# A change to a kernel

A Trainium2 kernel in raw Bass. Each change is traced through the code before it is run; then its result is given, and at the end why.

## The inputs

The reference program's inputs, by name, type and shape:

~~~text
x: float32 [6250, 128]
src: int32 [206250]
dst: int32 [206250]
edge_attr_64: float32 [206250, 64]
edge_weight: float32 [206250]
L0_gnn_Wk: float32 [128, 128]
L0_gnn_bk: float32 [128]
L0_gnn_Wm: float32 [128, 128]
L0_gnn_bm: float32 [128]
L0_gnn_Wq: float32 [128, 128]
L0_gnn_bq: float32 [128]
L0_gnn_W1: float32 [128, 128]
L0_gnn_b1: float32 [128]
L0_gnn_gamma: float32 [128]
L0_gnn_beta: float32 [128]
L0_gnn_W2: float32 [128, 128]
L0_gnn_b2: float32 [128]
L1_gnn_Wq: float32 [128, 128]
L1_gnn_bq: float32 [128]
L1_gnn_Wk: float32 [128, 128]
L1_gnn_bk: float32 [128]
L1_gnn_Wv: float32 [128, 128]
L1_gnn_bv: float32 [128]
L1_gnn_We: float32 [64, 8]
L1_gnn_be: float32 [8]
L1_gnn_Wo: float32 [128, 128]
L1_gnn_bo: float32 [128]
L2_gnn_W: float32 [4, 128, 32]
L2_gnn_a_src: float32 [4, 32, 1]
L2_gnn_a_dst: float32 [4, 32, 1]
L3_gnn_W1: float32 [128, 128]
L3_gnn_b1: float32 [128]
L3_gnn_W2: float32 [128, 128]
L3_gnn_b2: float32 [128]
~~~

## The kernel

This version passes the check below. Parts that the changes do not touch are left out, as marked.

~~~python
from contextlib import ExitStack
import concourse.bass as bass
from concourse import mybir
F32 = mybir.dt.float32
I32 = mybir.dt.int32
I16 = mybir.dt.int16
BF16 = mybir.dt.bfloat16
ALU = mybir.AluOpType
ACT = mybir.ActivationFunctionType
AX = mybir.AxisListType
P = 128
N, D, E = 6250, 128, 206250
EF = 64
# ... lines 14 to 18 left out
T = 1612
EP = P * T
K = 13
IT = T // K
assert EP >= E and T % (2 * K) == 0
PADN = 6271
assert N <= PADN < NPAD
# ... lines 26 to 28 left out
KE = 2 * K
NPAY = EP // (P * KE)
PW = 16
# ... lines 32 to 56 left out
def graph_layers_kernel(nc, A, out):
    with ExitStack() as ctx:
# ... lines 59 to 61 left out
        def S(name):
            if name not in sems:
                sems[name] = ctx.enter_context(nc.semaphore(name))
            return sems[name]
# ... lines 66 to 74 left out
        psR = ctx.enter_context(nc.psum_tensor("psR", [P, 4, 512], F32))
# ... lines 76 to 79 left out
        sum_ps = psR[:, :, :].rearrange("p a b -> p (a b)")
        HEADS_AT = 136 * (K + 1)
        xsb = sb("xsb", [P, NB, D])
        ident = sb("ident", [P, P])
        ones = sb("ones", [P, P])
        before = sb("before", [P, P])
        after = sb("after", [P, P])
# ... lines 87 to 97 left out
        we2 = sb("we2", [P, 16])
        be2 = sb("be2", [1, KE, 8])
# ... lines 100 to 107 left out
        restart = [sb(f"restart{o}", [P, IT, K + 1], BF16) for o in range(2)]
# ... lines 109 to 129 left out
        at = [0]
# ... lines 131 to 134 left out
        def w_view(n):
            a = work[:, at[0]:at[0] + n]
            at[0] += n
            assert at[0] <= WORK
# ... lines 139 to 149 left out
        def spare(a, n):
            assert a + n <= NEAR_K
# ... lines 152 to 155 left out
        attrs = [spare(3456 + b * KE * EF, KE * EF).rearrange("p (t w) -> p t w", w=EF) for b in range(2)]
        attrT = spare(6784, KE // 2 * P).rearrange("p (u r) -> p u r", r=P)
        pay0 = sb("payrow", [P, KE, PW])
        pcol_i = [sb(f"pcol_i{b}", [P, KE], I32) for b in range(2)]
        pcol_f = [sb(f"pcol_f{b}", [P, KE]) for b in range(2)]
# ... lines 161 to 185 left out
        NB2 = IT // 2
        assert NB2 >= NB
# ... lines 188 to 220 left out
        pays = [pay0, hst2[:, :, :].rearrange("p j d -> p (j d)")[:, 0:KE * PW].rearrange("p (t w) -> p t w", w=PW)]
# ... lines 222 to 238 left out
        class Pass:
            def __init__(self, name, H, dh, soft, tabs, tabd, near, W):
# ... lines 241 to 244 left out
                self.made = 3 if near is not None else 2
# ... lines 246 to 251 left out
            def total(self, what):
                half = IT // 2
                exps = IT if self.soft or self is PA else 0
                hold = self.near is not None
                return {"free0": 1 + half, "free1": 1 + half, "prep": 3, "dotted": IT * hold, "steps": self.steps * IT,
                        "near_in0": 16 * half * hold, "near_in1": 16 * half * hold, "made": self.made * IT, "held": IT * hold,
                        "laid": 1 + IT, "carried": 1 + IT, "laid0": half, "laid1": half, "arg": exps, "decay": exps, "scanned": IT,
# ... lines 259 to 264 left out
            def on(self, what, value):
                return self.s(what), value + self.base(what)
        PB = Pass("pB", H0, 0, True, k0_t, q0_t, qxb_t, 12)
# ... lines 268 to 279 left out
        PB.zt, PB.prod = spare(0, D * (K + 1)), spare(1792, K * D).rearrange("p (t f) -> p t f", f=D)
        PB.bv, PB.abig, PB.st = [spare(8448 + i * few, few) for i in range(3)]
        PB.psrow = psrow_src
        PB.steps, PB.needs = 9, [("spread_out", 16 * NN)]
# ... lines 284 to 287 left out
        PB.started = [("spread_out", 16 * NN)]
# ... lines 289 to 297 left out
        def constants_pool(g):
            g.memset(ident[:, :], 0.0).then_inc(S("c_fill"), 1)
            g.memset(before[:, :], 1.0).then_inc(S("c_fill"), 1)
            g.memset(after[:, :], 1.0).then_inc(S("c_fill"), 1)
            g.memset(ones[:, :], 1.0).then_inc(S("consts"), 1)
# ... lines 303 to 309 left out
            g.affine_select(out=ident[:, :], in_=ident[:, :], compare_op=ALU.not_equal, fill=1.0, base=0,
# ... lines 311 to 334 left out
        def dummies_pool(g):
# ... lines 336 to 339 left out
            g.memset(we2[:, :], 0.0).then_inc(S("dummies"), 1)
            g.memset(pay0[:, :, :], 0.0).then_inc(S("dummies"), 1)
            g.memset(half_p[:, :], P / 2 - 1.0).then_inc(S("dummies"), 1)
            for b in range(2):
                g.memset(pcol_i[b][:, :], 0).then_inc(S("dummies"), 1)
                g.memset(pcol_f[b][:, :], 0.0).then_inc(S("dummies"), 1)
# ... lines 346 to 373 left out
        def loads_sp(sp):
# ... lines 375 to 408 left out
            for j in range(2):
                load(we2[j * EF:(j + 1) * EF, j * 8:(j + 1) * 8], A["L1_gnn_We"])
                load(be2[:, j * K:(j + 1) * K, :], row("L1_gnn_be").unsqueeze(1).to_broadcast([1, K, 8]))
# ... lines 412 to 418 left out
            assert n[0] == NLOADS, n[0]
# ... lines 420 to 447 left out
        def flag_pe(pe):
            pe.wait_ge(S("keys_made"), 2)
            nc.tensor.matmul(psC[:, 0:1], ones[:, :], flag_f[:, 0:1], start=True, stop=True).then_inc(S("pe_made"), 1)
# ... lines 451 to 499 left out
        def sort_dve(v, o):
            q = Seq(v, S("sort_steps"), o * SORT_STEPS)
            b = Keys(X if o else keyin[0])
            turn = [0]
# ... lines 504 to 520 left out
            def turned(h):
                v.wait_ge(S("sort_uppers"), o * SORT_TURNS + 2 * turn[0] + h + 1)
            def beside_turn():
                if o or turn[0] < BESIDE_TURN:
                    return
                k = turn[0] - BESIDE_TURN
# ... lines 527 to 553 left out
            for lp in range(1, LOGP + 1):
                beside_turn()
                for h in range(2):
                    turned(h)
                    (flip_signed if lp < LOGP else flip_plain)(turn_half(b.oth, h), turn_half(sum_ps, h), turn_half(uppers, h), lp - 1)
# ... lines 559 to 567 left out
                turn[0] += 1
                beside_turn()
                for y in range(2):
                    turned(y)
                    order([turn_quarter(b.oth, 2 * x + y) for x in range(2)], turn_quarter(sum_ps, y), turn_quarter(uppers, 2 + y))
                b.swap()
                turn[0] += 1
# ... lines 575 to 581 left out
            assert q.k == SORT_STEPS, (q.k, SORT_STEPS)
            assert b.cur is SORTED_AT
# ... lines 584 to 586 left out
        def sort_act(act, o, lp):
            for back in range(2):
                turn = 2 * (lp - 1) + back
                for h in range(2):
                    act.wait_ge(S("sort_turns"), o * SORT_TURNS + 2 * turn + (2 if back and lp == 1 else h + 1))
                    if back:
                        to, a = turn_quarter(uppers, 2 + h), turn_quarter(sum_ps, 2 + h)
                    else:
                        to, a = pairs(turn_half(uppers, h), lp - 1)[1], pairs(turn_half(sum_ps, h), lp - 1)[1]
                    nc.scalar.copy(to, a).then_inc(S("sort_uppers"), 1)
        def sort_pe(pe, o, lp):
            n = sum(range(1, LOGC + 1)) + sum(range(1, lp)) + LOGC * (lp - 1)
            for back in range(2):
                turn = 2 * (lp - 1) + back
                steps = turn_steps[turn]
                n += lp if back else 0
                keys = Y if n % 2 else X
                for h in range(2):
                    pe.wait_ge(S("sort_steps"), o * SORT_STEPS + steps[h])
                    for c in range(C // P):
                        if (c // 4 % 2 if back and lp > 1 else c // 8) == h:
                            ins = nc.tensor.transpose(sum_ps[:, c * P:(c + 1) * P], keys[:, c * P:(c + 1) * P], ident[:, :])
# ... lines 609 to 672 left out
        def proj_turn_pe(pe, nm, g):
            pe.wait_ge(*proj_on(nm, "norm", g + 1))
            pe.wait_ge(*proj_on(nm, "ht", g + 1))
            for j in range(nb(g)):
                ins = nc.tensor.transpose(psA[:, j * P:(j + 1) * P], hst[:, j, :], ident[:, :])
# ... lines 678 to 685 left out
        def proj_act(act, nm, g):
# ... lines 687 to 689 left out
            nc.scalar.copy(hT[:, 1, 0:nb(g) * P], psA[:, 0:nb(g) * P]).then_inc(S("proj_ht"), 1)
# ... lines 691 to 728 left out
        def proj0_sort_act(act):
# ... lines 730 to 733 left out
            for g in range(NG):
# ... lines 735 to 737 left out
                nc.scalar.copy(hT[:, 0, :], psB[:, 3, :]).then_inc(S("ht0"), 1)
# ... lines 739 to 749 left out
                nc.scalar.copy(near_qk[:, :, g * BPG:g * BPG + n, :], psB[:, 0:2, 0:n * D].rearrange("p k (j d) -> p k j d", d=D))
                nc.scalar.copy(tab_m[g % 2][:, 0:n, :], psB[:, 2, 0:n * D].rearrange("p (j d) -> p j d", d=D)).then_inc(S("tab0"), 1)
            for lp in range(len(BEFORE_GROUP) + 1, LOGP + 1):
                sort_act(act, 0, lp)
        def proj0_sort_pe(pe):
            pe.wait_ge(S("act_made"), 2 * NB + 5)
            for g in range(NG):
# ... lines 757 to 759 left out
                for j in range(BPG):
                    ins = nc.tensor.transpose(psB[:, 3, j * P:(j + 1) * P], hst[:, j, :], ident[:, :])
# ... lines 762 to 764 left out
                for k, b in ((0, 1), (1, 0), (2, 2)):
                    nc.tensor.matmul(psB[:, b, :], ones[0:1, :], bcat0[0:1, k * D:(k + 1) * D].unsqueeze(1).to_broadcast([1, BPG, D]), start=True, stop=False)
# ... lines 767 to 803 left out
        def dst_act(act, again):
# ... lines 805 to 816 left out
            did(nc.scalar.copy(seg16[1].bitcast(I16), seg_i))
            did(nc.scalar.copy(segf[1], seg_i))
            do(nc.scalar.copy(head_i[1][:, :], seg_i[:, 0:1]))
# ... lines 820 to 822 left out
            did(nc.scalar.mul(diag2[:, 0, :], ident[:, :], segf[1][:, 0:1]))
            do(nc.scalar.mul(diag2[:, 1, :], ident[:, :], segf[1][:, T - 1:T]))
            act.wait_ge(S("dst_rows"), again + 1)
            do(nc.scalar.copy(end_rows[1][:, :], psB[:, 0, 0:2 * P]))
# ... lines 827 to 832 left out
            did(nc.scalar.copy(nt_i[1][:, 0:NN], nt_q[1][:, 0:NN]))
            assert steps[0] == base + DST_STEPS, steps
        def dst_pe(pe, again):
# ... lines 836 to 838 left out
            nc.tensor.matmul(psB[:, 0, 0:2 * P], ones[:, :], diag2[:, :, :].rearrange("p a b -> p (a b)"), start=True, stop=True).then_inc(S("dst_rows"), 1)
# ... lines 840 to 881 left out
        def src_pe(pe):
            pe.wait_ge(S("tables_made"), 1)
            nc.tensor.matmul(psC[:, 0:2 * P], ones[:, :], diag2[:, :, :].rearrange("p a b -> p (a b)"), start=True, stop=True).then_inc(S("ends_rows"), 1)
# ... lines 885 to 921 left out
        def spread_dst_pool(g_):
            g_.wait_ge(S("zeroed_a"), 16 * (IT // 2))
# ... lines 924 to 941 left out
        def src_dve(v):
# ... lines 943 to 945 left out
            proj0_wait(v)
            masks_dve(v, q, 1)
            v.wait_ge(S("raw_in"), 32)
            for h in range(2):
                c = h * (T - 1)
                q.did(nc.vector.tensor_scalar(ends_i[:, h:h + 1], raw_src[:, c:c + 1], 13, 0x1FFF, ALU.logical_shift_right, ALU.bitwise_and))
            q.wait()
            q.do(nc.vector.tensor_copy(ends_f[:, :], ends_i[:, :]))
            for h in range(2):
                q.did(nc.vector.tensor_scalar(diag2[:, h, :], ident[:, :], ends_f[:, h:h + 1], None, ALU.mult))
            q.wait()
            v.sem_inc(S("tables_made"), 1)
            q.do(nc.vector.tensor_scalar(seg_i, raw_src, 13, 0x1FFF, ALU.logical_shift_right, ALU.bitwise_and))
            q.do(nc.vector.tensor_copy(seg16[0].bitcast(I16), seg_i))
            v.sem_inc(S("tables_made"), 1)
            v.wait_ge(S("ends_rows"), 1)
            q.do(nc.vector.tensor_copy(end_rows[0][:, :], psC[:, 0:2 * P]))
            def parts(i):
                a, z = PARTS[i], PARTS[i + 1]
                n = z - a
                to = cmp_n[:, 0:n * P].rearrange("p (j r) -> p j r", r=P)
                q.do(nc.vector.tensor_tensor(to, end_rows[0][:, 0:P].unsqueeze(1).to_broadcast([P, n, P]),
                                             nid[:, a:z].unsqueeze(2).to_broadcast([P, n, P]), ALU.is_le))
                q.do(nc.vector.tensor_reduce(nt_q[0][:, a:z], to, AX.X, ALU.add))
                q.do(nc.vector.tensor_scalar(nt_q[0][:, a:z], nt_q[0][:, a:z], -1.0, 0.0, ALU.add, ALU.max))
                q.do(nc.vector.tensor_copy(nt_i[0][:, a:z], nt_q[0][:, a:z]))
                v.sem_inc(S("tables_made"), 1)
            def rest_of_keys():
                q.did(nc.vector.tensor_copy(head_i[0][:, :], seg_i[:, 0:1]))
                q.did(nc.vector.tensor_scalar(oth_i[0][:, 0:T], raw_src, 0x1FFF, 0, ALU.bitwise_and, ALU.bitwise_or))
                q.do(nc.vector.tensor_copy(segf[0], seg_i))
            def counts():
                q.do(nc.vector.tensor_tensor_scan(cnt[:, :], same, ones[:, 0:1].to_broadcast([P, T]), 0.0, ALU.mult, ALU.add))
            def dst_begins():
                v.wait_ge(S("nt_prev"), DST_AT + 2)
                begins_dve(v, q, 1, 0, NN, psA[:, 0:NN])
            beside = {0: rest_of_keys, 1: lambda: masks_dve(v, q, 0), 2: counts, DST_AT: lambda: ends_up_to_dve(v, q, 1, 0, NN),
                      DST_AT + 1: dst_begins}
            for i in range(len(PARTS) - 1):
                parts(i)
            for g in range(NG):
                a, z = g * BPG, g * BPG + nb(g)
                v.wait_ge(S("nt_counted"), 2 * NN + z)
                ends_up_to_dve(v, q, 0, a, z)
                if g in beside:
                    beside[g]()
                v.wait_ge(S("nt_prev"), g + 1 + (g > DST_AT))
                begins_dve(v, q, 0, a, z, psD[:, a:z])
        def masks_dve(v, q, o):
            same = same_at[o]
            seg, first, last = segf[o], end_rows[o][:, 0:P], end_rows[o][:, P:2 * P]
            q.do(nc.vector.tensor_scalar(same, seg, seg[:, 0:1], None, ALU.is_equal))
            q.do(nc.vector.tensor_reduce(mcar[:, 0:1], same, AX.X, ALU.add))
            q.do(nc.vector.scalar_tensor_tensor(out=mcar[:, 1:2], in0=nid[:, 0:1], scalar=float(T), in1=mcar[:, 0:1], op0=ALU.mult, op1=ALU.add))
            q.did(nc.vector.tensor_scalar(patch_i[o][:, :], mcar[:, 1:2], -1.0, None, ALU.add))
            q.did(nc.vector.tensor_tensor(same[:, 1:T], seg[:, 1:T], seg[:, 0:T - 1], ALU.is_equal))
            q.did(nc.vector.scalar_tensor_tensor(out=contT[o][:, :], in0=first, scalar=seg[:, T - 1:T], in1=after[:, :],
                                                 op0=ALU.is_equal, op1=ALU.mult))
            q.do(nc.vector.scalar_tensor_tensor(out=bias2[o][:, :], in0=last, scalar=seg[:, 0:1], in1=before[:, :],
                                                op0=ALU.is_equal, op1=ALU.mult))
            q.do(nc.vector.tensor_reduce(same[:, 0:1], bias2[o][:, :], AX.X, ALU.max))
            q.did(nc.vector.tensor_scalar(restart[o][:, :, 1:K + 1], same.rearrange("p (n t) -> p n t", t=K), BIG, -BIG, ALU.mult, ALU.add))
            q.do(nc.vector.tensor_scalar(bias2[o][:, :], bias2[o][:, :], BIG, -BIG, ALU.mult, ALU.add))
        def payload_in(sp, c):
            b = c % 2
            if c > 1:
                sp.wait_ge(S("attr_free"), c - 1)
            r0 = c * (P * KE)
            if isinstance(c, int) and c == NPAY - 1:
                left = E - c * P * KE
                w = left // KE
                parts = [(0, w // 16 * 16, KE), (w // 16 * 16, w, KE), (w, w + 1, left - w * KE)]
            else:
                parts = [(0, P, KE)]
            for j, (a, z, k) in enumerate(parts):
                done = S(f"attr_in{b}") if j == len(parts) - 1 else S("attr_part")
                if j and j == len(parts) - 1:
                    sp.wait_ge(S("attr_part"), 16 * 3 * j)
                r, n = r0 + a * KE, (z - a) * k
                sp.dma_start(attrs[b][a:z, 0:k, :], A["edge_attr_64"][bass.ds(r, n), :].rearrange("(p t) w -> p t w", t=k)).then_inc(done, 16)
# ... lines 1026 to 1071 stand in the diff
            with g_.Fori(0, IT // 2) as i:
                for b in range(2):
                    g_.wait_ge(S(f"paya_out{b}"), i * 16 + 16)
                    g_.wait_ge(S(f"paya_cols{b}"), i * 2 + 1)
                    g_.sem_inc(S("pool_go"), 1)
                    g_.tensor_copy(ix_s[b][:, :], oth_i[1][:, bass.ds(i * (2 * K) + b * K, K)]).then_inc(S(f"paya_ix{b}"), 1)
                    g_.wait_ge(S(f"paya_ix{b}"), i + 1)
                    g_.sem_inc(S("pool_go"), 1)
                    for k in range(K):
                        g_.indirect_dma_start(pay[b][:, k, :], None, pay_dram, bass.IndirectOffsetOnAxis(ap=ix_s[b][:, k:k + 1], axis=0))\
                          .then_inc(S(f"paya_in{b}"), 16)
        def paysort_dve(v):
            for b in range(2):
                v.sem_inc(S(f"paya_cols{b}"), 1)
            with v.Fori(0, IT // 2) as i:
                for b in range(2):
                    v.wait_ge(S(f"paya_in{b}"), i * (16 * K) + 16 * K)
                    cols = bass.ds(i * (2 * K) + b * K, K)
                    nc.vector.tensor_copy(oth_i[1][:, cols], pay[b][:, :, 0]).then_inc(S(f"paya_cols{b}"), 1)
                    nc.vector.tensor_copy(ew[:, cols], pay[b][:, :, 1]).then_inc(S(f"paya_cols{b}"), 1)
            for b in range(2):
                v.wait_ge(S(f"paya_cols{b}"), IT + 1)
        def weights_sp(sp):
            sp.wait_ge(S("ew_padded"), 1)
            edges_in(sp, (("edge_weight", ew),), S("ew_in"))
        def paysort_sp(sp):
            for b in range(2):
                sp.sem_inc(S(f"paya_out{b}"), 16)
            with sp.Fori(0, IT // 2) as i:
                for b in range(2):
                    sp.wait_ge(S(f"paya_in{b}"), i * (16 * K) + 16 * K)
                    sp.dma_start(paya_dram.rearrange("(p t) w -> p t w", t=T)[:, bass.ds(i * (2 * K) + b * K, K), :],
                                 pay[b][:, :, :]).then_inc(S(f"paya_out{b}"), 16)
            for b in range(2):
                sp.wait_ge(S(f"paya_out{b}"), 16 * (IT // 2) + 16)
        def pass_pool(g_, q):
            wd_s = q.tabs.shape[1]
            for nm in q.needs:
                g_.wait_ge(S(nm[0]), nm[1])
            if q.near is not None:
                g_.indirect_dma_start(head[:, 0:q.HF], None, q.tabd, bass.IndirectOffsetOnAxis(ap=head_i[q.o][:, 0:1], axis=0)).then_inc(q.s("head_in"), 16)
            with g_.Fori(0, IT // 2) as i:
                for b in range(2):
                    g_.wait_ge(*q.on(f"free{b}", i + 1))
                    if q is P1:
                        g_.wait_ge(q.own(f"next{b}"), i + 1)
                    g_.sem_inc(S("pool_go"), 1)
                    for k in range(K):
                        g_.indirect_dma_start(rows_s[b][:, k, 0:wd_s], None, q.tabs, bass.IndirectOffsetOnAxis(ap=ix_s[b][:, k:k + 1], axis=0))\
                          .then_inc(q.own(f"rows{b}"), 16)
        def heads(t, q):
            return t[:, 0:q.H, :]
        def f_by_t(a, f):
            return a[:, 0:f * (K + 1)].rearrange("p (f t) -> p f t", t=K + 1)
        def head_rows(q, at=0):
            base = near_ps[:, D * (K + 1):] if q is PB else sum_ps[:, HEADS_AT:]
            return base[:, at:at + q.H * (K + 1)].rearrange("p (h t) -> p h t", t=K + 1)
        def weights_at(q, b):
            if q is P3:
                return near_ps[:, b * 512:b * 512 + K]
            return sum_ps[:, HEADS_AT:HEADS_AT + q.H * K].rearrange("p (h t) -> p h t", t=K)
        def decay_at(q, b):
            return q.abig if q is PB or q is P3 and b else q.bv
        def terms(q):
            return f_by_t(q.bv if q is PB else sum_ps, q.F)
        def pass_dve(v, q):
            H, dh, F, HF = q.H, q.dh, q.F, q.HF
            f2 = lambda a: a.rearrange("p h t -> p (h t)")
            stv, bvv, hv = f_by_t(q.st, F), terms(q), f_by_t(near_ps, HF)
            summed = q.bv if q is PB else sum_ps
            bvh = bvv.rearrange("p (h j) t -> p h j t", h=H)
            p0 = Seq(v, q.s("prep"), q.base("prep"))
            if q in (PB, PA):
                v.wait_ge(S("spread_out"), (16, 32)[q.o] * NN)
            p0.did(nc.vector.memset(stv, 0.0))
            p0.did(nc.vector.memset(bvv[:, :, 0:1], 0.0))
            p0.did(nc.vector.memset(m_ext[:, :, :], -BIG))
            p0.wait()
            if q is PA:
                v.wait_ge(S("edges_ready"), 1)
            for b in range(2):
                nc.vector.tensor_copy(ix_s[b][:, :], oth_i[q.o][:, b * K:(b + 1) * K]).then_inc(q.s(f"free{b}"), 1)
            def hold_rows(n):
                v.wait_ge(*q.on("made", n * q.made + q.made))
                m = HF * (K + 1)
                nc.vector.tensor_tensor_scan(near_ps[:, 0:m], near_ps[:, 0:m], q.zt[:, 0:m], 0.0, ALU.mult, ALU.add).then_inc(q.s("held"), 1)
            def half(i, b, last):
# ... lines 1159 to 1226 left out
                else:
                    v.wait_ge(*q.on("made", n * q.made + q.made))
# ... lines 1229 to 1234 left out
                    c.do(nc.vector.tensor_tensor(w, w, rs[:, :, 2 * D + H:2 * D + 2 * H].rearrange("p t h -> p h t"), ALU.mult))
                    c.did(nc.vector.tensor_tensor(bvh[:, :, :, 1:K + 1].rearrange("p h j t -> p t h j"), rs[:, :, D:2 * D].rearrange("p t (h j) -> p t h j", h=H),
                                                  w.rearrange("p h t -> p t h").unsqueeze(3).to_broadcast([P, K, H, 32]), ALU.mult))
                elif dh:
                    off = D if q is P1 else 0
                    c.did(nc.vector.tensor_tensor(bvh[:, :, 0:dh, 1:K + 1].rearrange("p h j t -> p t h j"), rs[:, :, off:off + D].rearrange("p t (h j) -> p t h j", h=H),
                                                  w.rearrange("p h t -> p t h").unsqueeze(3).to_broadcast([P, K, H, dh]), ALU.mult))
                if q is not PB:
                    leave()
                c.wait()
                if not q.soft:
                    v.wait_ge(*q.on("laid", n + 1))
                c.do(nc.vector.tensor_tensor_scan(q.st[:, 0:F * (K + 1)], decay_at(q, b)[:, 0:F * (K + 1)], summed[:, 0:F * (K + 1)], 0.0, ALU.mult, ALU.add))
                v.sem_inc(q.s("scanned"), 1)
                assert c.k == q.steps, (q.name, c.k, q.steps)
            if q.near is not None:
                hold_rows(0)
            for i in range(IT // 2 - 1):
                for b in range(2):
                    half(i, b, False)
            for b in range(2):
                half(IT // 2 - 1, b, b == 1)
        def near_rows_act(act, q, i, b):
            n = i * 2 + b
            if not (isinstance(i, int) and i == 0 and b == 0):
                act.wait_ge(*q.on("held", n))
            act.wait_ge(*q.on(f"near_in{b}", i * 16 + 16))
            nc.scalar.copy(f_by_t(q.zt, q.HF)[:, :, 1:K + 1].rearrange("p f t -> p t f"), rows_d[b][:, :, :].rearrange("p t w -> p (t w)")[:, 0:K * q.HF].rearrange("p (t f) -> p t f", f=q.HF))\
              .then_inc(q.s("made"), 1)
        def near_start_act(act, q, i, b):
            n = i * 2 + b
            if isinstance(i, int) and i == 0 and b == 0:
                act.wait_ge(*q.on("head_in", 16))
                nc.scalar.copy(f_by_t(q.zt, q.HF)[:, :, 0:1], head[:, 0:q.HF].unsqueeze(2)).then_inc(q.s("made"), 1)
            else:
                act.wait_ge(*q.on("dotted", n))
                nc.scalar.copy(f_by_t(q.zt, q.HF)[:, :, 0:1], f_by_t(near_ps, q.HF)[:, :, K:K + 1]).then_inc(q.s("made"), 1)
            act.wait_ge(*q.on("made", n * 3 + 2))
            nc.scalar.activation(f_by_t(near_ps, q.HF), restart[q.o][:, bass.ds(n, 1), :].to_broadcast([P, q.HF, K + 1]), ACT.Exp).then_inc(q.s("made"), 1)
        def plain_decay_act(act, q, i, b):
            n = i * 2 + b
            return nc.scalar.activation(f_by_t(decay_at(q, b), q.F), restart[q.o][:, bass.ds(n, 1), :].to_broadcast([P, q.F, K + 1]), ACT.Exp)
        def restarts_act(act, q, n):
            nc.scalar.copy(heads(rst, q)[:, :, 1:K + 1], restart[q.o][:, bass.ds(n, 1), 1:K + 1].to_broadcast([P, q.H, K])).then_inc(q.own("restarts"), 1)
        def next_rows_act(act, q, i, b):
            nc.scalar.copy(ix_s[b][:, :], oth_i[q.o][:, bass.ds(i * (2 * K) + b * K + 2 * K, K)]).then_inc(q.own(f"next{b}"), 1)
        def weighted_act(act, q, i, b):
            nc.scalar.copy(weights_at(q, b), cnt[:, bass.ds(i * (2 * K) + b * K, K)]).then_inc(q.s("made"), 1)
            plain_decay_act(act, q, i, b).then_inc(q.s("made"), 1)
        def pass_act(act, q):
            H, dh, F, W = q.H, q.dh, q.F, q.W
            act.sem_inc(q.s("laid"), 1)
            act.sem_inc(q.s("carried"), 1)
            act.wait_ge(*q.on("prep", 3))
            bvh = terms(q).rearrange("p (h j) t -> p h j t", h=H)
            stv = f_by_t(q.st, F)
            def two(i, last):
                for b in range(2):
                    n = i * 2 + b
                    final = last and b
                    if q.near is not None and q is not PB and not final:
                        near_start_act(act, q, i + b, 1 - b)
                    if q is P1 and not last:
                        next_rows_act(act, q, i, b)
                    if q.soft or q is PA:
                        act.wait_ge(*q.on("arg", n + 1))
                    if q.soft:
                        if dh:
                            nc.scalar.activation(weights_at(q, b), heads(ww, q), ACT.Exp)
                        nc.scalar.activation(bvh[:, :, dh, 1:K + 1], heads(ww, q), ACT.Exp)
                        nc.scalar.activation(f_by_t(decay_at(q, b), F).rearrange("p (h j) t -> p h j t", h=H),
                                             heads(dd, q).unsqueeze(2).to_broadcast([P, H, dh + 1, K + 1]), ACT.Exp).then_inc(q.s("decay"), 1)
                    elif q is PA:
                        nc.scalar.activation(weights_at(q, b), heads(ww, q), ACT.Exp)
                        plain_decay_act(act, q, i, b).then_inc(q.s("decay"), 1)
                    elif not final:
                        weighted_act(act, q, i + b, 1 - b)
                    if q is PB and not final:
                        near_start_act(act, q, i + b, 1 - b)
                    if q is P1 and not final:
# ... lines 1315 to 1322 stand in the diff
                    if q is P1:
                        nc.scalar.copy(head_rows(q)[:, :, 0:1], heads(m_ext, q)[:, :, K:K + 1])
                    nc.scalar.copy(bvh.rearrange("p h j t -> p (h j) t")[:, :, 0:1], stv[:, :, K:K + 1]).then_inc(q.s("carried"), 1)
                    ins = nc.scalar.copy(pr[:, :, 0:F], stv[:, :, 1:K + 1].rearrange("p f t -> p t f"))
                    if q.soft:
                        ins = nc.scalar.copy(pr[:, :, F:F + H], heads(m_ext, q)[:, :, 1:K + 1].rearrange("p h t -> p t h"))
                    if q is PB:
                        ins = nc.scalar.copy(pr[:, :, F + H:F + H + 1].rearrange("p t w -> p (t w)"), cnt[:, bass.ds(i * (2 * K) + b * K, K)])
# ... lines 1331 to 1336 stand in the diff
                nc.scalar.copy(head_rows(q)[:, :, 0:1], heads(m_ext, q)[:, :, K:K + 1]).then_inc(q.own("restarts"), 1)
                restarts_act(act, q, 0)
            if q.near is not None:
                near_rows_act(act, q, 0, 0)
                near_start_act(act, q, 0, 0)
                near_rows_act(act, q, 0, 1)
            else:
                weighted_act(act, q, 0, 0)
            for i in range(IT // 2 - 1):
# ... lines 1346 to 1352 stand in the diff
                         q.psrow[b][:, 0:K * q.W]).then_inc(q.s(f"sent{b}"), 16)
        def bias_load(sp, n, b):
            sp.dma_start(pay[b][:, :, :].rearrange("p t w -> p (t w)"),
                         paya_dram.rearrange("(p t) w -> p (t w)", t=T)[:, bass.ds(n * (2 * K * PW) + b * K * PW, K * PW)])\
              .then_inc(S(f"bias_in{b}"), 16)
        def near_load(sp, q, i, b):
            sp.dma_start(rows_d[b][:, :, :].rearrange("p t w -> p (t w)")[:, 0:K * q.HF],
                         q.near[0:EP, :].rearrange("(p t) w -> p (t w)", t=T)[:, bass.ds(i * (2 * K * q.HF) + b * K * q.HF, K * q.HF)]).then_inc(q.s(f"near_in{b}"), 16)
        def pass_sp(sp, q):
            for b in range(2):
                sp.sem_inc(q.s(f"sent{b}"), 16)
            if q.near is not None:
                for nm in q.started:
                    sp.wait_ge(S(nm[0]), nm[1])
            for b in range(2):
                if q.near is not None:
                    near_load(sp, q, 0, b)
                if q is P1:
                    bias_load(sp, 0, b)
            def two(i, last):
                if q is PB:
                    zeros_chunk_sp(sp, i)
                for b in range(2):
                    if not last and q.near is not None:
                        sp.wait_ge(*q.on("made", i * 6 + (3 * b + 1)))
                        near_load(sp, q, i + 1, b)
# ... lines 1379 to 1389 stand in the diff
                payload_in(sp, 0)
                payload_in(sp, 1)
            peeled = 2 if q is PB else 1
            for i in range(IT // 2 - peeled):
                two(i, False)
            for i in range(IT // 2 - peeled, IT // 2):
                two(i, i == IT // 2 - 1)
        def maxima_dve(v, q, c):
            dw = q.dwide[:, 0:q.H * P].rearrange("p (h r) -> p h r", h=q.H)
            c.do(nc.vector.tensor_tensor(dw, ident[:, :].unsqueeze(1).to_broadcast([P, q.H, P]),
                                         heads(m_ext, q)[:, :, K:K + 1].to_broadcast([P, q.H, P]), ALU.mult))
            v.sem_inc(q.s("carry_dve"), 1)
        def carry_dve(v, q):
            H, dh, F = q.H, q.dh, q.F
            c = line(v)
            stv = q.st[:, 0:F * (K + 1)].rearrange("p (f t) -> p f t", t=K + 1)
            if not q.early:
                v.wait_ge(*q.on("laid", IT + 1))
            c.do(nc.vector.tensor_copy(cst[:, 0:F].unsqueeze(2), stv[:, :, K:K + 1]))
            if q is PB:
                c.do(nc.vector.tensor_copy(cst[:, F:F + 1], cnt[:, T - 1:T]))
            if q.soft:
                dw = q.dwide[:, 0:H * P].rearrange("p (h r) -> p h r", h=H)
                if not q.early:
                    maxima_dve(v, q, c)
                v.wait_ge(*q.on("carry_pe", 1))
                pm = q.maxima_ps[:, 0:H * P].rearrange("p (h r) -> p h r", h=H)
                c.do(nc.vector.tensor_tensor(dw, pm, bias2[q.o][:, :].unsqueeze(1).to_broadcast([P, H, P]), ALU.add))
                c.do(nc.vector.tensor_reduce(mcar[:, 0:H], dw, AX.X, ALU.max))
                c.do(nc.vector.tensor_tensor(dw, dw, mcar[:, 0:H].unsqueeze(2).to_broadcast([P, H, P]), ALU.subtract))
                v.sem_inc(q.s("carry_dve"), 1)
            else:
                v.sem_inc(q.s("carry_dve"), 1)
            v.wait_ge(*q.on("prow_in", 16))
            if q.soft:
                m = pmx[:, :, 0:H]
                pm = prow[:, F:F + H]
                c.do(nc.vector.tensor_tensor(m[:, 0], pm, mcar[:, 0:H], ALU.max))
                c.did(nc.vector.tensor_tensor(m[:, 1], pm, m[:, 0], ALU.subtract))
                c.did(nc.vector.tensor_tensor(m[:, 2], mcar[:, 0:H], m[:, 0], ALU.subtract))
                c.wait()
                v.sem_inc(q.s("carry_dve"), 1)
                v.wait_ge(*q.on("carry_act", 4))
                by_h = lambda a: a.rearrange("p (h d) -> p h d", h=H)
                wide = lambda k: m[:, k].unsqueeze(2).to_broadcast([P, H, dh + 1])
                v.wait_ge(*q.on("carry_pe", 3))
                c.did(nc.vector.tensor_tensor(by_h(prow[:, 0:F]), by_h(prow[:, 0:F]), wide(1), ALU.mult))
                c.did(nc.vector.tensor_tensor(by_h(cst[:, 0:F]), by_h(psD[:, 0:F]), wide(2), ALU.mult))
                c.did(nc.vector.tensor_copy(pm, m[:, 0]))
                c.wait()
                c.did(nc.vector.tensor_tensor(prow[:, 0:F], prow[:, 0:F], cst[:, 0:F], ALU.add))
                if q is PB:
                    c.did(nc.vector.tensor_tensor(prow[:, F + H:F + H + 1], prow[:, F + H:F + H + 1], psD[:, F:F + 1], ALU.add))
            else:
                v.wait_ge(*q.on("carry_pe", 1))
                c.did(nc.vector.tensor_tensor(prow[:, 0:F], prow[:, 0:F], psD[:, 0:F], ALU.add))
            c.wait()
            v.sem_inc(q.s("patched"), 1)
        def carry_pool(g_, q):
            for b in range(2):
                g_.wait_ge(*q.on(f"sent{b}", 16 * (IT // 2) + 16))
            at = bass.IndirectOffsetOnAxis(ap=patch_i[q.o][:, 0:1], axis=0)
            g_.indirect_dma_start(prow[:, 0:q.W], None, q.ps, at).then_inc(q.s("prow_in"), 16)
            g_.wait_ge(*q.on("patched", 1))
            g_.indirect_dma_start(q.ps, at, prow[:, 0:q.W], None).then_inc(q.s("prow_out"), 16)
        def carry_pe(pe, q):
            H, dh, F = q.H, q.dh, q.F
            pe.wait_ge(*q.on("carry_dve", 1))
            if not q.soft:
                nc.tensor.matmul(psD[:, 0:F], contT[q.o][:, :], cst[:, 0:F], start=True, stop=True).then_inc(q.s("carry_pe"), 1)
                return
            for a in range(0, H * P, 512):
                ins = nc.tensor.matmul(q.maxima_ps[:, a:a + 512], ones[:, :], q.dwide[:, a:a + 512], start=True, stop=True)
            ins.then_inc(q.s("carry_pe"), 1)
            pe.wait_ge(*q.on("carry_act", 1))
            for h in range(H):
                ins = nc.tensor.transpose(q.turned_ps[:, h * P:(h + 1) * P], q.wwide[:, h * P:(h + 1) * P], ident[:, :])
            ins.then_inc(q.s("carry_pe"), 1)
            pe.wait_ge(*q.on("carry_act", 2))
            for h in range(H):
# ... lines 1470 to 1474 left out
        def carry_act(act, q):
# ... lines 1476 to 1481 left out
            nc.scalar.copy(q.dwide[:, 0:n], q.turned_ps[:, 0:n]).then_inc(q.s("carry_act"), 1)
# ... lines 1483 to 1552 left out
        def end0_pe(pe):
            for g in range(NG):
# ... lines 1555 to 1557 left out
                for j in range(nb(g)):
                    ins = nc.tensor.transpose(psA[:, j * P:(j + 1) * P], ends(PA)[:, g * BPG + j, :], ident[:, :])
# ... lines 1560 to 1578 left out
        def end0_act(act):
            for g in range(NG):
                n = nb(g) * P
                act.wait_ge(S("e0_tr"), g + 1)
                nc.scalar.copy(hT[:, 0, 0:n], psA[:, 0:n]).then_inc(S("e0_at"), 1)
# ... lines 1584 to 1644 left out
        def end1_pe(pe):
            def turn(g):
                pe.wait_ge(S("e1_steps"), g * 3 + 3)
                for j in range(nb(g)):
                    ins = nc.tensor.transpose(psD[:, j * P:(j + 1) * P], vals[:, j, :], ident[:, :])
                ins.then_inc(S("end_tr"), 1)
# ... lines 1651 to 1659 left out
            turn(0)
            product(0)
            turn(1)
            for g in range(NG):
# ... lines 1664 to 1666 left out
                if g < NG - 2:
                    turn(g + 2)
                proj_pe(pe, "j2", w_2[:, :], D + 8, g)
        def end1_act(act):
            def turned(g):
                act.wait_ge(S("end_tr"), g + 2)
                nc.scalar.copy(hT[:, 0, 0:nb(g) * P], psD[:, 0:nb(g) * P]).then_inc(S("end_at"), 1)
# ... lines 1674 to 1680 left out
        def weights3_pe(pe):
            pe.wait_ge(S("loaded"), 16 * NLOADS)
            pe.wait_ge(S("consts"), CONSTS)
            for j in range(2):
                ins = nc.tensor.transpose(psA[:, j * P:(j + 1) * P], w3raw[:, j, :], ident[:, :])
            ins.then_inc(S("pe_made"), 1)
            pe.wait_ge(S("act_made"), 2 * NB + 3)
        def weights3_act(act):
            act.wait_ge(S("pe_made"), 2)
            nc.scalar.copy(w3t[:, :, :].rearrange("p a b -> p (a b)"), psA[:, 0:2 * P]).then_inc(S("act_made"), 1)
# ... lines 1691 to 1719 left out
        def end3_pe(pe):
            for g in range(NG):
                pe.wait_ge(S("e3_factors"), g * 2 + 2)
                for u, t in ((0, hst), (1, tab)):
                    for j in range(nb(g)):
                        ins = nc.tensor.transpose(psB[:, u, j * P:(j + 1) * P], t[:, j, 0:D], ident[:, :])
# ... lines 1726 to 1733 left out
        def end3_act(act):
            for g in range(NG):
                n = nb(g) * P
                act.wait_ge(S("end_tr"), g + (NG + 2))
                nc.scalar.copy(hT[:, :, 0:n], psB[:, 0:2, 0:n]).then_inc(S("end_at"), 1)
        def end3_sp(sp):
            sp.wait_ge(S("j3_out"), 16 * NG)
            sp.wait_ge(*P3.on("laid", IT + 1))
# ... lines 1742 to 1753 left out
        def _(sp):
# ... lines 1755 to 1763 left out
            for b in range(2):
                sp.wait_ge(S(f"pay_out{b}"), 16 * NPAY)
# ... lines 1766 to 1903 left out
~~~

## The check

Each version is built for the chip and then run in the instruction-level simulator with its race detector on. The run must end, and the outputs must be finite and agree with the reference within bounds. A version can fail by a data race, a semaphore race, a deadlock, NaN or inf, wrong values, a read of memory that it has not written, or a refusal by the build. The simulator fills memory that was never written with NaN and refuses most reads of bytes that still belong to an earlier tile.

## Change 1, to the kernel above

~~~diff
--- before.py
+++ after.py
@@ -1026,46 +1026,55 @@
                 sp.dma_start(pcol_i[b][a:z, 0:k], A["src"][bass.ds(r, n)].rearrange("(p t) -> p t", t=k)).then_inc(done, 16)
                 sp.dma_start(pcol_f[b][a:z, 0:k], A["edge_weight"][bass.ds(r, n)].rearrange("(p t) -> p t", t=k)).then_inc(done, 16)
         def payload_out(sp, c):
-            sp.wait_ge(S("pay_made"), c + 1)
+            sp.wait_ge(S("pay_made"), c * 2 + 2)
             for t in (pay_dram, paya_dram):
                 sp.dma_start(t[bass.ds(c * (P * KE), P * KE), :].rearrange("(p t) w -> p (t w)", t=KE), pays[c % 2].rearrange("p t w -> p (t w)")).then_inc(S(f"pay_out{c % 2}"), 16)
         PAY_AT = KE // 2 * P
-        PAY_N = KE // 2 * 16
+        UNIT = ((0, KE // 4 + 1), (KE // 4 + 1, KE // 2))
+        assert NPAY * 2 == IT
         def payload_pe(pe):
-            def products(c):
-                pe.wait_ge(S("attrT_in"), c + 1)
-                nc.tensor.matmul(sum_ps[:, PAY_AT:PAY_AT + PAY_N], ones[0:1, :], be2[:, :, :].rearrange("p t w -> p (t w)"), start=True, stop=False)
-                for u in range(KE // 2):
-                    ins = nc.tensor.matmul(sum_ps[:, PAY_AT + u * 16:PAY_AT + (u + 1) * 16], attrT[:, u, :], we2[:, :], start=False, stop=u == KE // 2 - 1)
-                ins.then_inc(S("pay_mm"), 1)
-            pe.wait_ge(*PB.on("prep", 3))
-            for c in range(NPAY):
-                if c:
-                    products(c - 1)
+            def turn(n):
+                c, (a, z) = n // 2, UNIT[n % 2]
                 pe.wait_ge(S(f"attr_in{c % 2}"), c // 2 * 48 + 48)
-                for u in range(KE // 2):
+                for u in range(a, z):
                     ins = nc.tensor.transpose(sum_ps[:, u * P:(u + 1) * P],
                                               attrs[c % 2][:, 2 * u:2 * u + 2, :].rearrange("p a w -> p (a w)"), ident[:, :])
                 ins.then_inc(S("attr_tr"), 1)
-            products(NPAY - 1)
-        def payload_act(act, c):
-            if c < NPAY:
-                act.wait_ge(S("attr_tr"), c + 1)
+            def products(n):
+                a, z = UNIT[n % 2]
+                pe.wait_ge(S("attrT_in"), n + 1)
+                nc.tensor.matmul(sum_ps[:, PAY_AT + a * 16:PAY_AT + z * 16], ones[0:1, :], be2[:, 2 * a:2 * z, :].rearrange("p t w -> p (t w)"), start=True, stop=False)
+                for u in range(a, z):
+                    ins = nc.tensor.matmul(sum_ps[:, PAY_AT + u * 16:PAY_AT + (u + 1) * 16], attrT[:, u, :], we2[:, :], start=False, stop=u == z - 1)
+                ins.then_inc(S("pay_mm"), 1)
+            pe.wait_ge(*PB.on("prep", 3))
+            turn(0)
+            turn(1)
+            for n in range(2, IT):
+                products(n - 2)
+                turn(n)
+            products(IT - 2)
+            products(IT - 1)
+        def payload_act(act, n):
+            c, b = n // 2, n // 2 % 2
+            a, z = UNIT[n % 2]
+            if n < IT:
+                act.wait_ge(S("attr_tr"), n + 1)
             if c:
-                act.wait_ge(S("pay_mm"), c)
-                nc.scalar.copy(pays[(c - 1) % 2][:, :, 2:10], sum_ps[:, PAY_AT:PAY_AT + PAY_N].rearrange("p (t w) -> p t w", w=8)).then_inc(S("pay_made"), 1)
-                act.wait_ge(S("pay_made"), c)
-            if c == NPAY:
+                act.wait_ge(S("pay_mm"), n - 1)
+                nc.scalar.copy(pays[1 - b][:, 2 * a:2 * z, 2:10], sum_ps[:, PAY_AT + a * 16:PAY_AT + z * 16].rearrange("p (t w) -> p t w", w=8)).then_inc(S("pay_made"), 1)
+                act.wait_ge(S("pay_made"), n - 1)
+            if n >= IT:
                 return
-            b = c % 2
-            nc.scalar.copy(attrT[:, :, :].rearrange("p a b -> p (a b)"), sum_ps[:, 0:PAY_AT])\
+            nc.scalar.copy(attrT[:, a:z, :].rearrange("p a b -> p (a b)"), sum_ps[:, a * P:z * P])\
               .then_inc(S("attrT_in"), 1)
-            if c > 1:
-                act.wait_ge(S(f"pay_out{b}"), c // 2 * 32)
-            nc.scalar.copy(pays[b][:, :, 0:1].rearrange("p t w -> p (t w)"), pcol_i[b][:, :]).then_inc(S("pay_cols"), 1)
-            nc.scalar.copy(pays[b][:, :, 1:2].rearrange("p t w -> p (t w)"), pcol_f[b][:, :]).then_inc(S("pay_cols"), 1)
-            act.wait_ge(S("pay_cols"), c * 2 + 2)
-            act.sem_inc(S("attr_free"), 1)
+            if n % 2:
+                if c > 1:
+                    act.wait_ge(S(f"pay_out{b}"), c // 2 * 32)
+                nc.scalar.copy(pays[b][:, :, 0:1].rearrange("p t w -> p (t w)"), pcol_i[b][:, :]).then_inc(S("pay_cols"), 1)
+                nc.scalar.copy(pays[b][:, :, 1:2].rearrange("p t w -> p (t w)"), pcol_f[b][:, :]).then_inc(S("pay_cols"), 1)
+                act.wait_ge(S("pay_cols"), c * 2 + 2)
+                act.sem_inc(S("attr_free"), 1)
         def paysort_pool(g_):
             for b in range(2):
                 g_.wait_ge(S(f"pay_out{b}"), 16 * NPAY)
@@ -1315,8 +1324,6 @@
                         restarts_act(act, q, n + 1)
                     if q.near is not None and not last:
                         near_rows_act(act, q, i + 1, b)
-                    if q is PB and not b:
-                        payload_act(act, i)
                     act.wait_ge(*q.on("scanned", n + 1))
                     act.wait_ge(*q.on(f"sent{b}", i * 16 + 16))
                     pr = q.psrow[b][:, 0:K * W].rearrange("p (t w) -> p t w", w=W)
@@ -1331,6 +1338,8 @@
                     ins.then_inc(q.s("laid"), 1)
                     act.wait_ge(*q.on("laid", n + 2))
                     act.sem_inc(q.s(f"laid{b}"), 1)
+                    if q is PB:
+                        payload_act(act, n)
             if q is P1:
                 for b in range(2):
                     act.sem_inc(q.own(f"next{b}"), 1)
@@ -1346,7 +1355,8 @@
                 two(i, False)
             two(IT // 2 - 1, True)
             if q is PB:
-                payload_act(act, NPAY)
+                payload_act(act, IT)
+                payload_act(act, IT + 1)
         def pass_store(sp, q, i, b):
             sp.wait_ge(*q.on(f"laid{b}", i + 1))
             sp.dma_start(q.ps[0:EP, :].rearrange("(p t) w -> p (t w)", t=T)[:, bass.ds(i * (2 * K * q.W) + b * K * q.W, K * q.W)],
@@ -1379,11 +1389,11 @@
                     if not last and q is P1:
                         sp.wait_ge(S(f"bias_used{b}"), i + 1)
                         bias_load(sp, i + 1, b)
-                    if q is PB and not b and i + 2 < NPAY:
-                        payload_in(sp, i + 2)
-                    if q is PB and b and i:
-                        payload_out(sp, i - 1)
                     pass_store(sp, q, i, b)
+                if q is PB and i:
+                    payload_out(sp, i - 1)
+                if q is PB and i + 2 < NPAY:
+                    payload_in(sp, i + 2)
                 if q is PB and last:
                     payload_out(sp, i)
             if q is PB:
~~~

### Trace

1. The diff, in order.
- `payload_out`: waits `pay_made` >= `c * 2 + 2`, formerly `c + 1`.
- `PAY_N` goes. `UNIT` = ((0,7),(7,13)) for KE 26. The new assert wants NPAY*2 == IT.
- `payload_pe`: 124 units, each with `turn(n)` and `products(n)`. It touches `sum_ps`, `attrT`, `attr_tr`, `attrT_in` and `pay_mm`.
- `payload_act(act, n)`: per half chunk, with the column copies and `attr_free` on odd n only.
- `pass_act`: the call moves from before the `scanned` wait at b=0 to after `laid` for both b, with tail calls IT and IT+1.
- `pass_sp`: `payload_out(i-1)` and then `payload_in(i+2)` follow both stores.

2. Constants. T = 1612, so NPAY = 1612/26 = 62 and IT = 124; the assert holds. `PAY_AT` = 1664. Unit 0 turns columns 0:896 and unit 1 turns 896:1664. Products land in 1664:1776 and 1776:1872. `be2[:, 0:14, :]` gives 112 columns and `be2[:, 14:26, :]` gives 96, matching the outputs. All product columns lie in 1536:2048, one bank, as one matmul requires. Each transpose also stays in one bank.

3. Are the half-chunk values counted right? `payload_act(n)` drains `products(n-2)`, which is the (n-1)th `pay_mm`, and waits `pay_mm` >= n-1. For n=2 that is 1; for n=61 it is 60; for n=125 it is 124. `pay_made` becomes n-1 after call n. Chunk c is finished by call 2c+3, giving 2c+2, exactly the SP wait. `pays[1 - b]` at n=124 (c=62, b=0) is `pays[1]`, where chunk 61 belongs. The counts agree.

4. Could `attrT` be overwritten too early? Call n copies into half n%2, last read by `products(n-2)`; the preceding `pay_mm` wait covers it. `turn(n)` rewrites the PSUM half after `products(n-2)`, which waited `attrT_in` >= n-1, so copy n-2 was complete. `products(n)` overwrites payload columns read at call n; ACT waits `pay_made` >= n-1 before the copy that raises `attrT_in` to n+1. Byte by byte, the handoffs are ordered.

5. Accumulation bits: `products(0)` uses `start=True` and clears bits in the bank at 1536. Could this break the sibling group? PE runs one group to its end before the next, and clearing leaves data alone, as the Trainium skill's PSUM page says. Unit 1's transpose of u=12 (1536:1664) falls between groups, never inside one. No open partial sum is lost.

6. Input buffers. `attr_free` reaches c+1 at call 2c+1, after `attr_tr` >= 2c+2 and both column copies. `payload_in(i+2)` waits for i+1, so transposes and column reads of chunk i are complete. For ACT's `pcol` reads, PE waited for the full 48 in `turn` and ACT waits `attr_tr`, so all three loads are covered. The last chunk's intermediate parts use `attr_part`, and each last part waits for them, as the printed code shows.

7. Output buffers. The columns of chunk c are written at call 2c+1 after `pay_out` reaches `c // 2 * 32`. For c=2 that is 32, from the two DMAs of chunk 0. The matmul half of chunk c is written later, at 2c+2 and 2c+3, behind the same wait. `payload_out` reads only after 2c+2. Nothing open here.

8. Can the new positions hang? In SP trip i, `payload_out(i-1)` needs `pay_made` 2i, supplied by call 2i+1, which follows `laid` of n=2i+1. That call needs `pay_out` of chunk i-2, issued at the end of SP trip i-1. It needs `turn(2i+1)`, whose chunk i loads were issued at the end of trip i-2, or at the start for chunks 0 and 1. In the last trip, `payload_out(60)` needs 122 from call 123; `payload_out(61)` needs 124 from call 125. The chain moves forward. PE ends with products 122 and 123, released by `attrT_in` 123 and 124.

9. PSUM banks, at the start. `turn(0)` raises `attr_tr` to 1, and `turn(1)` follows with no wait on ACT. Its u=7 writes columns 896:1024. Call 0 waits only for `attr_tr` >= 1 and reads `sum_ps[:, 0:896]`. Bank 1 is 512:1024, so PE writes the bank that ACT reads, on all partitions. Does anything order them? `attr_in0` is satisfied for both turns, and the wait for 2 comes only in call 1. ACT's other waits concern PB's steps, not PE's second turn. Disjoint columns do not help: the Trainium skill's PSUM page makes the hazard bank by quadrant and says the hardware raises an error rather than stalling.

10. A middle trip. Once copy 10 raises `attrT_in` to 11, PE may run `products(10)` in bank 3 and `turn(12)` in banks 0 and 1. Call 11 waits `attr_tr` >= 12, already met by `turn(11)`, and `pay_mm` >= 10, which is `products(9)`. It then reads 1776:1872 (bank 3) and 896:1664 (banks 1, 2, 3). Neither wait covers `products(10)` or `turn(12)`. A long PB step between calls usually separates them in time, but no semaphore does.

11. The tail removes even that distance. Call 123 raises `attrT_in` to 124, which releases `products(123)`: a bias matmul and six products into 1776:1872. ACT makes two short column copies, then call 124 waits `pay_mm` >= 123, met by `products(122)`, and reads 1664:1776 of the same bank 3. The two can overlap in time, depending on the durations.

12. Did the old form have this exposure? It raised `attr_tr` only after all transposes, and PE then waited for `attrT_in` before touching `sum_ps`; ACT read the payload columns before that copy. PE and ACT alternated strictly. The software overlap is new, and the split at 7 is not a bank boundary. Some of PB's DVE lines are left out, so other users of these banks cannot be judged; the PE/ACT pair suffices.

13. Weighing. Counts, byte hazards, shapes and progress hold. The unclosed item is bank sharing between PE writes and ACT reads, met first at `turn(1)` against call 0's copy and repeated to the end. It needs no particular schedule to be unordered, though a detector that counts only overlap in time or in bytes might miss the early ones. The forecast is a PSUM bank conflict reported as a data race.

Verdict before the run: it fails with a data race (chance of passing: 29 in 100).

### Result

The version failed with a data race.

~~~text
PsumBankConflict: PSUM bank conflict (core 0): Activation READ(psR) and the earlier PE WRITE(psR) both use PSUM bank 5, partitions 0-31, and nothing orders them: the earlier instruction is PE instruction #512 and engine Activation is only synchronized with PE instructions through #511.
Prior Instruction I-38950 :  PE Matmult wait:S[attr_in0]>=48 out=[dt.float32@psR_set+896:[[2048, 128], [1, 128]]] in=[dt.float32@ident_set:[[128, 128], [1, 128]], dt.float32@work_set+4352:[[14900, 128], [1, 128]]] start_tensor_calc=True stop_tensor_calc=True is_transpose=True tile_size=(128, 128) tile_position=(0, 0) 
Current Instruction I-26628 : ACT TensorCopy wait:S[attr_tr]>=1 out=[dt.float32@work_set+6784:[[14900, 128], [1, 896]]] in=[dt.float32@psR_set:[[2048, 128], [1, 896]]]  update:S[attrT_in]++1
~~~

## Trying a fix

Step 9 found it: ACT's wait `attr_tr` >= 1 releases its read of columns 0:896, while PE #512, the transpose at `psR` +896, belongs to `turn(1)` and shares bank 5. Steps 10 and 11 add bank 3. Each unit needs its own banks, products included.

~~~diff
--- before.py
+++ after.py
@@ -1030,5 +1030,8 @@
             for t in (pay_dram, paya_dram):
                 sp.dma_start(t[bass.ds(c * (P * KE), P * KE), :].rearrange("(p t) w -> p (t w)", t=KE), pays[c % 2].rearrange("p t w -> p (t w)")).then_inc(S(f"pay_out{c % 2}"), 16)
-        PAY_AT = KE // 2 * P
+        def unit_at(n):
+            a, z = UNIT[n % 2]
+            t = n % 2 * 1024
+            return t, t + (z - a) * P
         UNIT = ((0, KE // 4 + 1), (KE // 4 + 1, KE // 2))
         assert NPAY * 2 == IT
@@ -1036,15 +1039,17 @@
             def turn(n):
                 c, (a, z) = n // 2, UNIT[n % 2]
+                t = unit_at(n)[0]
                 pe.wait_ge(S(f"attr_in{c % 2}"), c // 2 * 48 + 48)
                 for u in range(a, z):
-                    ins = nc.tensor.transpose(sum_ps[:, u * P:(u + 1) * P],
+                    ins = nc.tensor.transpose(sum_ps[:, t + (u - a) * P:t + (u - a + 1) * P],
                                               attrs[c % 2][:, 2 * u:2 * u + 2, :].rearrange("p a w -> p (a w)"), ident[:, :])
                 ins.then_inc(S("attr_tr"), 1)
             def products(n):
                 a, z = UNIT[n % 2]
+                m = unit_at(n)[1]
                 pe.wait_ge(S("attrT_in"), n + 1)
-                nc.tensor.matmul(sum_ps[:, PAY_AT + a * 16:PAY_AT + z * 16], ones[0:1, :], be2[:, 2 * a:2 * z, :].rearrange("p t w -> p (t w)"), start=True, stop=False)
+                nc.tensor.matmul(sum_ps[:, m:m + (z - a) * 16], ones[0:1, :], be2[:, 2 * a:2 * z, :].rearrange("p t w -> p (t w)"), start=True, stop=False)
                 for u in range(a, z):
-                    ins = nc.tensor.matmul(sum_ps[:, PAY_AT + u * 16:PAY_AT + (u + 1) * 16], attrT[:, u, :], we2[:, :], start=False, stop=u == z - 1)
+                    ins = nc.tensor.matmul(sum_ps[:, m + (u - a) * 16:m + (u - a + 1) * 16], attrT[:, u, :], we2[:, :], start=False, stop=u == z - 1)
                 ins.then_inc(S("pay_mm"), 1)
             pe.wait_ge(*PB.on("prep", 3))
@@ -1056,6 +1061,8 @@
             products(IT - 2)
             products(IT - 1)
+            pe.wait_ge(S("pay_made"), IT)
         def payload_act(act, n):
             c, b = n // 2, n // 2 % 2
+            t, m = unit_at(n)
             a, z = UNIT[n % 2]
             if n < IT:
@@ -1063,9 +1070,9 @@
             if c:
                 act.wait_ge(S("pay_mm"), n - 1)
-                nc.scalar.copy(pays[1 - b][:, 2 * a:2 * z, 2:10], sum_ps[:, PAY_AT + a * 16:PAY_AT + z * 16].rearrange("p (t w) -> p t w", w=8)).then_inc(S("pay_made"), 1)
+                nc.scalar.copy(pays[1 - b][:, 2 * a:2 * z, 2:10], sum_ps[:, m:m + (z - a) * 16].rearrange("p (t w) -> p t w", w=8)).then_inc(S("pay_made"), 1)
                 act.wait_ge(S("pay_made"), n - 1)
             if n >= IT:
                 return
-            nc.scalar.copy(attrT[:, a:z, :].rearrange("p a b -> p (a b)"), sum_ps[:, a * P:z * P])\
+            nc.scalar.copy(attrT[:, a:z, :].rearrange("p a b -> p (a b)"), sum_ps[:, t:m])\
               .then_inc(S("attrT_in"), 1)
             if n % 2:
~~~

Unit 0 takes 0:896 and products 896:1008, unit 1 takes 1024:1792 and 1792:1888: two banks each. Same-unit handoffs already wait on `attrT_in`, `attr_tr` and `pay_mm`. Call 124 now reads bank 1, so PE's last wait, `pay_made` >= 124, keeps later matmuls off both tail reads; calls 124 and 125 need no later PE work. The risk left is a left-out user of `sum_ps` or a second fault the first one hid. Chance of passing: 77 in 100.

The patched version passed the check.

The run confirms that the parity-owned banks close the reported conflict and that no second fault follows in the simulator; the version was not run on a chip. It cures the fault and keeps the half-chunk overlap. The closing wait `pay_made` >= `IT` guards against matmuls whose banks stand in left-out lines, a precaution. It gives up PE's freedom to go on before call 125's read.

## Why change 1 failed

The rule is that two engines' accesses to one PSUM bank and quadrant must be ordered: the Trainium skill's PSUM page says to guard by bank and quadrant, not by address. Before the change, PE wrote one chunk's products and then the next chunk's transposes, ACT read both only after the last of those writes, and PE's next payload write came only after ACT's copy, so sharing a bank was harmless.

On a chip, simultaneous access raises `PSUM_COLLISION` and can return wrong data. Whether the named pair would overlap in time was not run, but nothing prevents it. The tail pair, `products(123)` against call 124's read, has little work between them.

The trace in hindsight. The forecast was right. Step 9 decided it: it named the exact pair and the missing wait. Its bank 1, counted within `psR`, is the message's bank 5.

The result settles step 13's doubt: the detector judges order, not overlap in time or shared bytes. Step 10's claim that a long PB step "usually separates them in time" was a guess, and step 12 left the omitted DVE lines open.

The further conflicts of steps 10 and 11, among them the products in one shared bank and the tail, were not reported, since the run stopped at the first. The patched version has neither: its products sit in 896:1008 and 1792:1888, in different banks.

To carry over. When a handoff through PSUM between two of PE, ACT and DVE is split into units that run ahead of each other, compute the bank and quadrants of every write and every read. Each pair of accesses from different engines in one bank and quadrant needs a wait that orders it, or banks or quadrants of its own, even if the columns are disjoint.
